# A change to a kernel

A Trainium2 kernel in raw Bass. Each change is traced through the code before it is run; then its result is given, and at the end why.

## The inputs

From the reference program:

~~~python
kernel_name = 'mk_conv_preact_d4_conv_nhwc192_991a51'
~~~

The reference program's inputs, by name, type and shape:

~~~text
x: float32 [8, 64, 64, 192]
L0_conv_cpe1_w: float32 [192, 1, 3, 3]
L0_conv_cpe1_b: float32 [192]
L0_conv_ln1_w: float32 [192]
L0_conv_ln1_b: float32 [192]
L0_conv_in_proj_w: float32 [902, 192]
L0_conv_conv1d_w: float32 [512, 4]
L0_conv_conv1d_b: float32 [512]
L0_conv_dt_bias: float32 [6]
L0_conv_A_log: float32 [6]
L0_conv_D_skip: float32 [6]
L0_conv_rms_w: float32 [384]
L0_conv_out_proj_w: float32 [192, 384]
L0_conv_cpe2_w: float32 [192, 1, 3, 3]
L0_conv_cpe2_b: float32 [192]
L0_conv_ln2_w: float32 [192]
L0_conv_ln2_b: float32 [192]
L0_conv_fc1_w: float32 [768, 192]
L0_conv_fc1_b: float32 [768]
L0_conv_fc2_w: float32 [192, 768]
L0_conv_fc2_b: float32 [192]
L1_conv_in_proj_w: float32 [768, 192]
L1_conv_conv_w: float32 [384, 1, 3, 3]
L1_conv_conv_b: float32 [384]
L1_conv_x_proj_weight: float32 [4, 44, 384]
L1_conv_dt_projs_weight: float32 [4, 384, 12]
L1_conv_dt_projs_bias: float32 [4, 384]
L1_conv_A_logs: float32 [1536, 16]
L1_conv_Ds: float32 [1536]
L1_conv_out_norm_w: float32 [384]
L1_conv_out_norm_b: float32 [384]
L1_conv_out_proj_w: float32 [192, 384]
L2_conv_w: float32 [3, 3, 1, 192]
L2_conv_b: float32 [192]
L3_conv_w: float32 [3, 3, 1, 192]
L3_conv_b: float32 [192]
~~~

## The kernel

This version passes the check below. Parts that the changes do not touch are left out, as marked.

~~~python
from contextlib import ExitStack
import concourse.bass as bass
from concourse import mybir
F32 = mybir.dt.float32
BF16 = mybir.dt.bfloat16
ALU = mybir.AluOpType
ACT = mybir.ActivationFunctionType
B, H, W, C = 8, 64, 64, 192
L = H * W
P = 96
NH = C // P
GROUP = 6
T = 512
NT = L // T
# ... lines 15 to 17 left out
HEADS, HD, DS = 6, 64, 64
# ... lines 19 to 23 left out
NP = N2 + 1
MLP = 4 * C
NM = MLP // 128
CENTRE = 4
AHEAD = 4
PE_TAPS = (CENTRE, 3, 5, 1)
TWO, ONE, WIDE = dict(beside=(7, 1), pe_share=(0, 3, 3, 3, 3, 3, 3, 3)), dict(beside=(7,), pe_share=(0, 3, 3, 4, 4, 3, 3, 4)), dict(beside=(7, 1), pe_share=(0, 3, 3, 3, 3, 3, 3, 3, 3, 3, 3, 3))
SLOT = L
# ... lines 32 to 35 left out
def window(tap, r0, r1):
    dy, dx = tap // 3 - 1, tap % 3 - 1
    ya, yb = max(r0, -dy), min(r1, H - dy)
    xa, xb = max(0, -dx), min(W, W - dx)
    return (ya, yb, xa, xb), (ya + dy, yb + dy, xa + dx, xb + dx)
class Stage:
    held, turn = None, 0
    def __init__(self, nc, *names, repeats=False):
        self.nc, self.names, self.repeats, self.stack = nc, names, repeats, ExitStack()
    def __enter__(self):
        Stage.turn = 1 - Stage.turn
        self.sems = [self.stack.enter_context(self.nc.semaphore(f"{n}_{'ab'[Stage.turn]}")) for n in self.names]
        return self.sems
    def __exit__(self, *e):
        if e[0] is None:
            numbers = sorted(s.num for s in self.sems)
            first = 0
            for i in range(1, len(numbers) + 1):
                if i == len(numbers) or numbers[i] != numbers[i - 1] + 1:
                    self.nc.gpsimd.sem_clear(range(numbers[first], numbers[i - 1] + 1))
                    first = i
            if self.repeats:
                self.nc.all_engine_barrier()
        if Stage.held is not None:
            Stage.held.close()
        Stage.held = self.stack
class Chip:
    def __init__(self, nc, ctx):
# ... lines 64 to 66 left out
        self.arena = sb("arena", [128, SLOTS * SLOT + EXTRA])
        self.ps = ctx.enter_context(nc.psum_tensor("ps", [128, 8, T], F32))
        self.ident = sb("ident", [128, 128])
# ... lines 70 to 73 left out
        self.gn_mean = sb("gn_mean", [P, NH])
        self.gn_rstd = sb("gn_rstd", [P, NH])
# ... lines 76 to 81 left out
    def slots(self, first, n, parts=128):
        return self.arena[0:parts, first * SLOT:(first + n) * SLOT].rearrange("p (t l) -> p t l", t=n)
    def start(self, slot):
        self.top = slot * SLOT
    def take(self, *shape, parts=128):
        n = 1
        for x in shape:
            n *= x
        a = self.arena[0:parts, self.top:self.top + n]
        self.top += n
        assert self.top <= SLOTS * SLOT + EXTRA, self.top
        if len(shape) == 2:
            return a.rearrange("p (a b) -> p a b", a=shape[0])
        if len(shape) == 3:
            return a.rearrange("p (a b c) -> p a b c", a=shape[0], b=shape[1])
        return a
def constants(m):
    nc = m.nc
    with Stage(nc, "filled", "cut", "grouped") as (filled, cut, grouped), nc.Block() as block:
        @block.gpsimd
        def _(pool):
            nc.gpsimd.memset(m.ident[:, :], 0.0).then_inc(filled, 1)
            nc.gpsimd.memset(m.sel[:, :], 0.0).then_inc(filled, 1)
            nc.gpsimd.memset(m.eps[:, :], 1e-5)
            pool.wait_ge(filled, 2)
            nc.gpsimd.affine_select(out=m.ident[:, :], in_=m.ident[:, :], compare_op=ALU.not_equal, fill=1.0,
                                    base=0, pattern=[[-1, 128]], channel_multiplier=1)
            for i in range(3):
                nc.gpsimd.affine_select(out=m.sel[:, :], in_=m.sel[:, :], compare_op=ALU.not_equal, fill=1.0,
                                        base=-32 * i, pattern=[[-1, 32]], channel_multiplier=1).then_inc(cut, 1)
                pool.wait_ge(cut, i + 1)
            nc.gpsimd.memset(m.group[:, :], 1.0 / GROUP).then_inc(grouped, 1)
            g3 = m.group[:, :].rearrange("p (g c) -> p g c", c=GROUP)
            for i, (base, step) in enumerate(((0, 1), (GROUP - 1, -1))):
                pool.wait_ge(grouped, i + 1)
                nc.gpsimd.affine_select(out=g3, in_=g3, compare_op=ALU.is_ge, fill=0.0, base=base,
                                        pattern=[[-GROUP * step, P // GROUP], [0, GROUP]], channel_multiplier=step).then_inc(grouped, 1)
def bring(m, sp, brought, loads):
    with m.nc.allow_non_contiguous_dma(reason="columns of small vectors"):
        for dst, src in loads:
            sp.dma_start(dst, src).then_inc(brought, 16)
    if loads:
# ... lines 124 to 148 stand in the diff
            def link(ins):
                nonlocal n
                n += 1
# ... lines 152 to 159 stand in the diff
                    link(ins)
                link(nc.vector.bn_aggr(mv[:, h, :], m.gn_stats[:, h, :]))
            nc.vector.tensor_copy(dev, mv[:, :, 0]).then_inc(stats_done, 1)
            dve.wait_ge(mean_mm, 1)
            link(nc.vector.tensor_copy(m.gn_mean[:, :], m.ps[0:P, 0, 0:NH]))
            link(nc.vector.tensor_tensor(dev, dev, m.gn_mean[:, :], ALU.subtract))
            link(nc.vector.tensor_tensor(dev, dev, dev, ALU.mult))
            nc.vector.tensor_tensor(dev, dev, mv[:, :, 1], ALU.add).then_inc(var_in, 1)
            dve.wait_ge(var_mm, 1)
# ... lines 169 to 181 stand in the diff
            nc.tensor.matmul(m.ps[0:P, 0, 0:NH], m.group[:, :], dev, start=True, stop=True).then_inc(mean_mm, 1)
            pe.wait_ge(var_in, 1)
            nc.tensor.matmul(m.ps[0:P, 1, 0:NH], m.group[:, :], dev, start=True, stop=True).then_inc(var_mm, 1)
class Taps:
    NAMES = ("taps_loaded", "centre")
    def __init__(self, m, n, parts, weight, bias, own=False, slot=SLOTS, side=None):
        self.m, self.n, self.parts, self.weight, self.bias, self.own = m, n, parts, weight, bias, own
        m.start(slot)
        self.w = m.take(n, 9, parts=parts)
        self.b = m.take(n, parts=parts)
        self.diag = m.take(n * len(PE_TAPS), parts, parts=parts)
        self.side = m.slots(side, 2, parts).rearrange("p a (b c l) -> p (a b) c l", b=2, c=2) if side is not None else None
    def sync(self, sp, loaded):
        nc = self.m.nc
# ... lines 196 to 201 stand in the diff
        if self.own:
            nc.gpsimd.tensor_scalar(w[:, :, 4:5], w[:, :, 4:5], 1.0, None, ALU.add).then_inc(centre, 1)
            pool.wait_ge(centre, 1)
        for t in range(self.n):
            for i, tap in enumerate(PE_TAPS):
                nc.gpsimd.tensor_scalar(self.diag[:, t * len(PE_TAPS) + i, :], self.m.ident[0:self.parts, 0:self.parts],
                                        w[:, t, tap:tap + 1], None, ALU.mult)
def conv3x3(m, src, dst, taps, residual=None, silu=False, out=None, loads=(), beside=(), pe_share=()):
    nc, n, parts = m.nc, taps.n, taps.parts
    w, bcol, diag = taps.w, taps.b, taps.diag
    steps = [(t, r) for t in range(n) for r in range(0, H, ROWS)]
    src4 = src.rearrange("p t (h w) -> p t h w", w=W)
    last = len(steps) - 1
    side = taps.side
    def pe_taps(i):
        return PE_TAPS[:pe_share[i]]
    def dve_taps(i):
        own = [tap for tap in range(9) if tap not in pe_taps(i) and tap not in beside]
        return own if i else [CENTRE] + [tap for tap in own if tap != CENTRE]
# ... lines 221 to 224 left out
    for group in groups:
        count += 2 * len(dve_taps(group[0][0]))
        for piece, (i, _) in enumerate(group):
            tapped_all[i] = count - 1 + piece
    def rows(v, t, r):
        return v[:, t, r * W:(r + ROWS) * W]
    def moved(i, tap):
        t, r = steps[i]
        (ya, yb, _, _), (sa, _, _, _) = window(tap, r, r + ROWS)
        return t, ya, yb - ya, sa
    def banks(i):
        return m.ps[0:parts, (2 * i) % 8:(2 * i) % 8 + 2, :]
    own = len(beside)
    with Stage(nc, "taps_mm", "taken", "tapped", "side_done", "filled", "gathered", "side_added", "silu_out", "stored", "brought") as (
# ... lines 239 to 250 stand in the diff
            def gather(i):
                n, (t, r) = gathers * i, steps[i]
                whole_side = side[:, i % AHEAD, 0, :]
                for j, tap in enumerate(beside):
                    t, ya, height, _ = moved(i, tap)
                    pool.wait_ge(side_done, own * i + j + 1)
                    if j == 0 and height < ROWS:
                        nc.gpsimd.memset(whole_side[:, height * W:], 0.0).then_inc(filled, 1)
                        pool.wait_ge(filled, t + 1)
                    if j:
                        part = whole_side[:, (ya - r) * W:(ya - r + height) * W]
                        nc.gpsimd.tensor_tensor(part, part, side[:, i % AHEAD, j, 0:height * W], ALU.add).then_inc(gathered, 1)
                if residual is not None:
                    if own > 1:
                        pool.wait_ge(gathered, n + own - 1)
                    nc.gpsimd.tensor_tensor(whole_side, whole_side, rows(residual, t, r), ALU.add).then_inc(gathered, 1)
            if own:
                gather(0)
                for i, (t, r) in enumerate(steps):
# ... lines 270 to 274 left out
                    nc.gpsimd.tensor_tensor(rows(dst, t, r), rows(dst, t, r), side[:, i % AHEAD, 0, :], ALU.add).then_inc(side_added, 1)
            elif residual is not None:
                for i, (t, r) in enumerate(steps):
                    pool.wait_ge(taken, i + 1)
                    nc.gpsimd.tensor_tensor(rows(dst, t, r), rows(dst, t, r), rows(residual, t, r), ALU.add).then_inc(side_added, 1)
        @block.tensor
        def _(pe):
            for i in range(1, len(steps)):
                t, r = steps[i]
                if i >= 4:
                    pe.wait_ge(taken, i - 3)
                for half in range(2):
                    r0 = r + half * ROWS // 2
                    acc = m.ps[0:parts, (2 * i + half) % 8, :].rearrange("p (h w) -> p h w", w=W)
                    for j, tap in enumerate(pe_taps(i)):
                        (ya, yb, xa, xb), (sa, sb_, ca, cb) = window(tap, r0, r0 + ROWS // 2)
                        ins = nc.tensor.matmul(acc[:, ya - r0:yb - r0, xa:xb], diag[:, t * len(PE_TAPS) + j, :],
                                               src4[:, t, sa:sb_, ca:cb], start=(j == 0), stop=(j == len(pe_taps(i)) - 1))
                ins.then_inc(taps_mm, 1)
        @block.scalar
        def _(act):
            def products(i):
                if i >= AHEAD and own:
                    act.wait_ge(side_added, i - AHEAD + 1)
                for j, tap in enumerate(beside):
                    t, _, height, sa = moved(i, tap)
                    nc.scalar.activation(side[:, i % AHEAD, j, 0:height * W], src[:, t, sa * W:(sa + height) * W], ACT.Copy,
                                         scale=w[:, t, tap:tap + 1]).then_inc(side_done, 1)
            def through_silu(i):
                t, r = steps[i]
                act.wait_ge(side_added, i + 1)
                nc.scalar.activation(rows(dst, t, r), rows(dst, t, r), ACT.Silu).then_inc(silu_out, 1)
            for i in range(AHEAD):
                products(i)
            for i, (t, r) in enumerate(steps):
                act.wait_ge(tapped, tapped_all[i])
                nc.scalar.activation(rows(dst, t, r).rearrange("p (a b) -> p a b", a=2), banks(i),
                                     ACT.Silu if silu and not own else ACT.Identity, bias=bcol[:, t:t + 1]).then_inc(taken, 1)
                if silu and own and i >= 2:
# ... lines 314 to 316 left out
            if silu and own:
# ... lines 318 to 320 left out
        def _(dve):
            before = 0
            for group in groups:
                for j in range(len(dve_taps(group[0][0]))):
                    for piece, (i, half) in enumerate(group):
                        t, tap = steps[i][0], dve_taps(i)[j]
                        r, height = steps[i][1], ROWS
                        if half is not None:
                            r, height = r + half * ROWS // 2, ROWS // 2
                        if j:
                            dve.wait_ge(tapped, before + 2 * j - 1 + piece)
                        elif i:
                            dve.wait_ge(taps_mm, i)
                        acc = banks(i).rearrange("p a (h w) -> p (a h) w", w=W)
                        (ya, yb, xa, xb), (sa, sb_, ca, cb) = window(tap, r, r + height)
                        o = acc[:, ya - steps[i][1]:yb - steps[i][1], xa:xb]
                        x, wcol = src4[:, t, sa:sb_, ca:cb], w[:, t, tap:tap + 1]
                        if i == 0 and j == 0:
                            ins = nc.vector.tensor_scalar(o, x, wcol, None, ALU.mult)
                        else:
                            ins = nc.vector.scalar_tensor_tensor(o, x, wcol, o, ALU.mult, ALU.add)
                        ins.then_inc(tapped, 1)
                before += 2 * len(dve_taps(group[0][0]))
class LayerNorm:
    NAMES = ("ln_summed", "ln_mean", "ln_centred", "ln_squared", "ln_sq_summed", "ln_var", "ln_log", "ln_rstd", "ln_scaled",
             "ln_out")
    def __init__(self, m, n, parts, wcol, bcol, which=""):
        self.m, self.n, self.parts, self.wcol, self.bcol, self.which = m, n, parts, wcol, bcol, which
# ... lines 349 to 353 left out
        self.names = [self.key(x) for x in self.NAMES]
# ... lines 355 to 390 left out
    def dve_scale(self, dve, s, k=0):
# ... lines 392 to 394 left out
        for t in range(self.n):
            nc.vector.tensor_tensor(self.xc[:, t, :], self.xc[:, t, :], self.rstd, ALU.mult).then_inc(s[self.key("ln_scaled")], 1)
# ... lines 397 to 401 left out
    def act_rstd(self, act, s, bank, k=0):
        nc, ps = self.m.nc, self.m.ps
        act.wait_ge(s[self.key("ln_var")], k + 1)
        nc.scalar.activation(self.rstd, ps[0:self.parts, bank, :], ACT.Ln, bias=self.m.eps[0:self.parts, :]).then_inc(
            s[self.key("ln_log")], 1)
        act.wait_ge(s[self.key("ln_log")], k + 1)
        nc.scalar.activation(self.rstd, self.rstd, ACT.Exp, scale=-0.5).then_inc(s[self.key("ln_rstd")], 1)
    def act_out(self, act, s, out, k=0):
        nc = self.m.nc
        for t in range(self.n):
            act.wait_ge(s[self.key("ln_scaled")], self.n * k + t + 1)
            nc.scalar.activation(out[:, t, :], self.xc[:, t, :], ACT.Identity, scale=self.wcol[:, t:t + 1],
                                 bias=self.bcol[:, t:t + 1]).then_inc(s[self.key("ln_out")], 1)
def columns(vector, parts):
    return vector.rearrange("(t p) -> p t", p=parts)
def mlp_weights(m, a):
# ... lines 418 to 422 left out
    loads = [(w1, a["fc1_w"].rearrange("(t p) o -> p t o", p=P)), (w2, a["fc2_w"].rearrange("(t p) o -> p t o", p=128)),
             (b1, columns(a["fc1_b"], 128)), (cols[:, 0, :], columns(a["ln2_w"], P)),
             (cols[:, 1, :], columns(a["ln2_b"], P)), (cols[:, 2, :], columns(a["fc2_b"], P))]
    return (w1, w2, b1, cols), loads
def mlp(m, x2, x, weights):
# ... lines 428 to 458 left out
    def norm_vector(dve, at, i, step):
        if step == "centre":
# ... lines 461 to 480 left out
    def first_scalar(act, at, i, step, o):
# ... lines 482 to 485 left out
        nc.scalar.activation(g[i % 2][:, o, :], m.ps[:, FC1 + u % 4, :], ACT.Gelu, bias=b1[:, o:o + 1]).then_inc(at["gelu_done"], 1)
# ... lines 487 to 494 left out
    def second_vector(dve, at, i, step, c):
        n = i * NH + c
        blk = tokens(x, i)[:, c, :]
        if step == "residual":
# ... lines 499 to 506 left out
    def at_step(s, eng, at, *three):
# ... lines 508 to 512 left out
        return [bound(s - 2 + i, do) for i, do in enumerate(three)]
    with Stage(nc, *names) as sems, nc.Block() as block:
        at = dict(zip(names, sems))
        @block.scalar
        def _(act):
            for s in range(NT + 2):
                first, norm = at_step(s, act, at, None, first_scalar, norm_scalar)[1:]
                norm("square")
                first("gelu", 0)
                first("gelu", 1)
                first("gelu", 2)
                first("gelu", 3)
                first("gelu", 4)
                first("gelu", 5)
                nc.scalar.preload_act_table_set(LN_EXP)
                norm("rstd")
                norm("norm")
        @block.tensor
        def _(pe):
            for s in range(NT + 2):
                second, first, norm = at_step(s, pe, at, second_tensor, first_tensor, norm_tensor)
                second("fc2", 0)
                norm("mean")
                first("fc1", 0)
                first("fc1", 1)
                first("fc1", 2)
                first("fc1", 3)
                first("fc1", 4)
                norm("var")
                first("fc1", 5)
                second("fc2", 1)
        @block.vector
        def _(dve):
            ln.constants().then_inc(at["filled"], 1)
            for s in range(NT + 2):
                second, first, norm = at_step(s, dve, at, second_vector, None, norm_vector)
                second("residual", 0)
                norm("centre")
                second("add", 0)
                norm("scale")
                second("residual", 1)
                second("add", 1)
        @block.gpsimd
        def _(pool):
            for s in range(NT + 2):
                norm = at_step(s, pool, at, None, None, norm_gpsimd)[2]
                norm("sum")
                norm("squares")
def ssd_weights(m, a):
# ... lines 562 to 567 left out
    loads = [(w["zdt"][:, :, 0:D2], in_w[:, :, 0:D2]), (w["zdt"][:, :, D2:DIN0], in_w[:, :, 2 * D2 + 2 * DS:]),
# ... lines 569 to 575 left out
    return w, loads
def ssd(m, xs, weights, taps):
# ... lines 578 to 580 left out
    after = m.take(Q)
# ... lines 582 to 602 left out
    xb = m.take(NP, 3 + T)
# ... lines 604 to 608 left out
    with Stage(nc, "filled", "negated", *Taps.NAMES) as (filled, negated, taps_loaded, centre), nc.Block() as block:
        @block.sync
        def _(sp):
            taps.sync(sp, taps_loaded)
        @block.vector
        def _(dve):
            ln.constants()
            nc.vector.memset(xb[:, :, 0:3], 0.0)
        @block.scalar
        def _(act):
            nc.scalar.activation(neg_a, neg_a, ACT.Exp).then_inc(negated, 1)
            act.wait_ge(negated, 1)
            nc.scalar.mul(neg_a, neg_a, -1.0)
            for t in range(N2):
                nc.scalar.activation(w_out[:, t, :], w_out[:, t, :], ACT.Copy, scale=rms[:, t:t + 1])
        @block.gpsimd
        def _(pool):
            nc.gpsimd.memset(upto, 1.0).then_inc(filled, 1)
            nc.gpsimd.memset(after, 1.0).then_inc(filled, 1)
            nc.gpsimd.memset(ones, 1.0)
            nc.gpsimd.memset(state, 0.0)
            pool.wait_ge(filled, 2)
            nc.gpsimd.affine_select(out=upto, in_=upto, compare_op=ALU.is_ge, fill=0.0, base=0,
                                    pattern=[[1, Q]], channel_multiplier=-1)
            nc.gpsimd.affine_select(out=after, in_=after, compare_op=ALU.is_gt, fill=0.0, base=0,
                                    pattern=[[-1, Q]], channel_multiplier=1)
            taps.gpsimd(pool, taps_loaded, centre)
# ... lines 636 to 642 left out
    nth = {j: n for n, j in enumerate(ORDER)}
    by_dve = [j for j in ORDER if j]
    names = ("zdt_mm", "zdt_in", "xbc_mm", "xbc_in", "conv_first", "conv_tap", "conv_pool", "kept_pool", "kept_dve", "dt_in", "dt_step",
# ... lines 646 to 648 left out
             "skipped") + LayerNorm.NAMES
# ... lines 650 to 654 left out
    def front_scalar(act, at, b, step, q=None):
        xbc, zdt = xbc_of[b % 2], zdt_of[b % 2]
        if step == "zdt":
# ... lines 658 to 661 left out
            nc.scalar.copy(zdt[:, q, :], m.ps[:, bank(b + 1, ZDT[q]), 0:DIN0]).then_inc(at["zdt_in"], 1)
        elif step == "dt":
# ... lines 664 to 668 left out
            nc.scalar.activation(dtw, dte, ACT.Identity, bias=1.0).then_inc(at["dt_step"], 1)
            act.wait_ge(at["dt_step"], 4 * b + 3)
            nc.scalar.activation(dtl, dtw, ACT.Ln).then_inc(at["dt_step"], 1)
        elif step == "xbc":
# ... lines 673 to 678 left out
            nc.scalar.copy(xb[:, q, 3:], m.ps[:, bank(b + 1, XBC[nth[q]]), :]).then_inc(at["xbc_in"], 1)
# ... lines 680 to 682 left out
            nc.scalar.activation(xbc[:, q, :], xb[:, q, 0:T], ACT.Copy, scale=cw[:, q, 0:1]).then_inc(at["conv_first"], 1)
# ... lines 684 to 687 left out
        elif step == "silu":
# ... lines 689 to 691 left out
            for j in ORDER:
# ... lines 693 to 696 left out
                if j < BC:
                    ins = nc.scalar.activation(xbc[:, j, :], xbc[:, j, :], ACT.Silu, bias=cb[:, j:j + 1])
                else:
                    nc.scalar.activation(xbc[0:DS, BC, :], xbc[0:DS, BC, :], ACT.Silu, bias=cb[0:DS, BC:BC + 1])
                    ins = nc.scalar.activation(xbc[0:DS, BC + 1, :], xbc[DS:128, BC, :], ACT.Silu, bias=cb[DS:128, BC:BC + 1])
            ins.then_inc(at["silu_out"], 1)
    def front_tensor(pe, at, b, step, q=None):
# ... lines 704 to 732 left out
        elif step == "sums":
            pe.wait_ge(at["da_done"], b + 1)
            pe.wait_ge(at["xbc_in"], NP * b + 3)
            for j, lhs in enumerate((upto, after, ones)):
# ... lines 737 to 739 left out
    def front_vector(dve, at, b, step, q=None):
# ... lines 741 to 747 left out
        elif step == "dt":
# ... lines 749 to 755 left out
            nc.vector.tensor_tensor(da_of[b % 2], dt_of[b % 2].rearrange("p (q h) -> p q h", q=NQ),
                                    neg_a.rearrange("p (o h) -> p o h", o=1).broadcast_to([128, NQ, HEADS]),
                                    ALU.mult).then_inc(at["da_done"], 1)
        elif step == "conv":
# ... lines 760 to 762 left out
            for k in range(1, 4):
                if k > 1:
                    dve.wait_ge(at["conv_tap"], before + k - 1)
                nc.vector.scalar_tensor_tensor(xbc[:, q, :], xb[:, q, k:k + T], cw[:, q, k:k + 1], xbc[:, q, :],
                                               ALU.mult, ALU.add).then_inc(at["conv_tap"], 1)
            nc.vector.tensor_copy(xb[:, q, 0:3], xb[:, q, T:T + 3]).then_inc(at["kept_dve"], 1)
    def front_gpsimd(pool, at, b):
        xbc = xbc_of[b % 2]
        pool.wait_ge(at["conv_first"], NP * b + 1)
        for k in range(1, 4):
            if k > 1 or b:
                pool.wait_ge(at["conv_pool"], 6 * b + 2 * (k - 1))
            nc.gpsimd.tensor_tensor(product, xb[:, 0, k:k + T], cw[:, 0, k:k + 1].broadcast_to([128, T]),
                                    ALU.mult).then_inc(at["conv_pool"], 1)
            pool.wait_ge(at["conv_pool"], 6 * b + 2 * k - 1)
            nc.gpsimd.tensor_tensor(xbc[:, 0, :], xbc[:, 0, :], product, ALU.add).then_inc(at["conv_pool"], 1)
        nc.gpsimd.tensor_copy(xb[:, 0, 0:3], xb[:, 0, T:T + 3]).then_inc(at["kept_pool"], 1)
    def back_scalar(act, at, b, step, q=None):
        n = NQ * b + (q or 0)
        if step == "tok":
# ... lines 783 to 785 left out
            nc.scalar.copy(xtok[:, q, :], m.ps[:, q % 2, 0:D2 + DS]).then_inc(at["tok_out"], 1)
# ... lines 787 to 793 left out
        elif step == "rms":
            act.wait_ge(at["squared"], NQ * (b + 1))
            nc.scalar.activation(ss, ss, ACT.Ln, scale=1.0 / D2, bias=m.eps[:, :]).then_inc(at["rms_log"], 1)
# ... lines 797 to 799 left out
            for q in range(NQ):
                nc.scalar.activation(y[:, q, :], y[:, q, :], ACT.Copy, scale=ss[:, q:q + 1]).then_inc(at["y_normed"], 1)
    def back_tensor(pe, at, b, step, q=None):
        xbc, n = xbc_of[b % 2], NQ * b + (q or 0)
        if step == "tok":
# ... lines 805 to 813 left out
            for j, w in enumerate((128, 128, 128, DS)):
                ins = nc.tensor.transpose(m.ps[:, q % 2, offs[j]:offs[j] + w], xbc[0:w, j, q * Q:(q + 1) * Q],
                                          m.ident[0:w, 0:w])
# ... lines 817 to 847 left out
    def back_vector(dve, at, b, step, q=None):
        zdt, dt, dec = zdt_of[b % 2], dt_of[b % 2], dec_of[b % 2]
        n = NQ * b + q
        if step == "xdt":
# ... lines 852 to 854 left out
            nc.vector.tensor_tensor(by_head(xdt[:, q, :]), by_head(xtok[:, q, 0:D2]),
                                    heads(dt[:, q * HEADS:(q + 1) * HEADS]), ALU.mult).then_inc(at["xdt_done"], 1)
# ... lines 857 to 861 left out
            nc.vector.tensor_tensor(by_head(xdl[:, q, :]), by_head(xdt[:, q, :]), heads(dec[:, 1, q, :]),
                                    ALU.mult).then_inc(at["xdl_done"], 1)
        elif step == "score":
            dve.wait_ge(at["cb_mm"], n + 1)
            nc.vector.tensor_tensor(cbm[:, q % 2, :], m.ps[:, 0, 0:Q], upto, ALU.mult).then_inc(at["cbm_done"], 1)
# ... lines 867 to 869 left out
            nc.vector.tensor_tensor(e3, e3, cbm[:, q % 2, :].rearrange("p (o i) -> p o i", o=1).broadcast_to([128, HEADS, Q]),
                                    ALU.mult).then_inc(at["scored_done"], 1)
# ... lines 872 to 874 left out
            nc.vector.tensor_tensor(by_head(state), by_head(state), heads(dec[0:DS, 2, q, :]), ALU.mult).then_inc(at["state_decayed"], 1)
            if q == 0 and b:
                dve.wait_ge(at["yt_mm"], N2 * b)
            nc.vector.tensor_tensor(by_head(y[:, q, :]), by_head(m.ps[:, INTER, 0:D2]), heads(dec[:, 0, q, :]),
                                    ALU.mult).then_inc(at["y_inter"], 1)
# ... lines 880 to 882 left out
        elif step == "y":
# ... lines 884 to 891 left out
            nc.vector.tensor_tensor(yq, yq, zdt[:, q, 0:D2], ALU.mult).then_inc(at["y_gated"], 1)
    def tail_scalar(act, at, b, step):
        for t in range(N2):
            act.wait_ge(at["yt_mm"], N2 * b + t + 1)
            nc.scalar.copy(yt[:, t, :], m.ps[:, 2 + t, :]).then_inc(at["yt_out"], 1)
# ... lines 897 to 915 left out
    def back_gpsimd(pool, at, b, step, q):
        n = NQ * b + q
        if step == "decays":
# ... lines 919 to 921 left out
            nc.gpsimd.tensor_tensor(r[:, q % 2, :].rearrange("p (h i) -> p h i", h=HEADS),
                                    upto.rearrange("p (o i) -> p o i", o=1).broadcast_to([128, HEADS, Q]),
                                    heads(da_of[b % 2][:, q, :], Q), ALU.mult).then_inc(at["r_done"], 1)
        elif step == "skip":
            pool.wait_ge(at["xdt_done"], n + 1)
            nc.gpsimd.tensor_tensor(by_head(xtok[:, q, 0:D2]), by_head(xtok[:, q, 0:D2]), heads(skip), ALU.mult).then_inc(at["skipped"], 1)
# ... lines 928 to 966 left out
    with Stage(nc, *names) as sems, nc.Block() as block:
# ... lines 968 to 1032 left out
        def _(dve):
            for s in range(NT + 3):
                tail, back, front, norm = at_step(s, dve, at, tail_vector, back_vector, front_vector, norm_vector)
                norm("centre")
                back("xdt", 0)
                back("xdt", 1)
                back("xdt", 2)
                back("xdt", 3)
                norm("scale")
                tail("out")
                back("score", 0)
                back("score", 1)
                back("y", 0)
                back("score", 2)
                back("y", 1)
                back("score", 3)
                front("dt_in")
                back("y", 2)
                back("y", 3)
                front("dt")
                front("conv", 3)
                front("conv", 1)
                front("conv", 2)
        @block.gpsimd
        def _(pool):
            norm_gpsimd(pool, at, 0, "sum")
            for s in range(NT + 3):
                back, front, norm, ahead = at_step(s, pool, at, None, back_gpsimd, front_gpsimd, norm_gpsimd, norm_gpsimd)[1:]
                back("decays", 0)
                norm("squares")
                back("skip", 0)
                ahead("sum")
                back("decays", 1)
                back("skip", 1)
                back("skip", 2)
                front()
                back("decays", 2)
                back("decays", 3)
                back("skip", 3)
def project(m, xn, xa, w, x, x1):
    nc = m.nc
    with Stage(nc, "proj_mm", "act_taken", "dve_taken", "stored") as (proj_mm, act_taken, dve_taken, stored), nc.Block() as block:
        steps = [(i, c) for i in range(NT) for c in range(N2)]
        @block.sync
        def _(sp):
            for h in range(NH):
                sp.dma_start(x1[:, h, :], x[:, h, :]).then_inc(stored, 16)
            sp.wait_ge(stored, 16 * NH)
        @block.tensor
        def _(pe):
            for n, (i, c) in enumerate(steps):
                if n >= 8:
                    pe.wait_ge(dve_taken if n % 2 else act_taken, n // 2 - 3)
                for t in range(NH):
                    ins = nc.tensor.matmul(m.ps[:, n % 8, :], w[:, t, c * 128:(c + 1) * 128], xn[:, t, i * T:(i + 1) * T],
                                           start=(t == 0), stop=(t == NH - 1))
                ins.then_inc(proj_mm, 1)
        @block.scalar
        def _(act):
            for n, (i, c) in enumerate(steps):
                if n % 2 == 0:
                    act.wait_ge(proj_mm, n + 1)
                    nc.scalar.copy(xa[:, c, i * T:(i + 1) * T], m.ps[:, n % 8, :]).then_inc(act_taken, 1)
        @block.vector
        def _(dve):
            for n, (i, c) in enumerate(steps):
                if n % 2:
                    dve.wait_ge(proj_mm, n + 1)
                    nc.vector.tensor_copy(xa[:, c, i * T:(i + 1) * T], m.ps[:, n % 8, :]).then_inc(dve_taken, 1)
# ... lines 1102 to 1114 left out
def scan_weights(m, a):
# ... lines 1116 to 1124 left out
    loads = []
    for k in range(K4):
        src = xw[:, k, :].rearrange("(t p) c -> p t c", p=128)
# ... lines 1128 to 1135 left out
def selective_scan(m, xc, y, weights, rows):
# ... lines 1137 to 1155 left out
    parts = m.take(T, parts=P).bitcast(BF16).rearrange("p (a b) -> p a b", a=2)
# ... lines 1157 to 1159 left out
    IN, CB, AH = 3, 6, 7
# ... lines 1161 to 1189 left out
    with Stage(nc, *names) as sems, nc.Block() as block:
        at = dict(zip(names, sems))
        @block.vector
        def _(dve):
            def scan(b, n, t):
# ... lines 1195 to 1215 left out
                nc.vector.tensor_tensor_scan(flip(states(b, n, t)), flip(decays), flip(adds),
                                             carry[:, k, N2 * n + t:N2 * n + t + 1], ALU.mult, ALU.add).then_inc(at["scanned"], 1)
            def times_c(b, n):
# ... lines 1219 to 1226 left out
                nc.vector.tensor_tensor(out, out, each, ALU.mult).then_inc(at["hc_ready"], 1)
# ... lines 1228 to 1312 left out
        def _(pe):
# ... lines 1314 to 1372 left out
            def take_old(b, t):
# ... lines 1374 to 1380 left out
                else:
                    nc.tensor.matmul(shaped(b, m.ps[:, t, :]), m.ident[:, :], block_of(b, y, t), start=True, stop=False)
            def add_up(b, n, t):
# ... lines 1384 to 1389 left out
                nc.tensor.matmul(m.ps[:, t, :], m.ident[:, :], states(b, n, t), start=False,
# ... lines 1391 to 1487 left out
        def _(act):
            def high(b):
# ... lines 1490 to 1494 left out
                nc.scalar.copy(parts[0:P, b % 2, :], m.ps[0:P, AH, :]).then_inc(at["hi_out"], 1)
            def keep_rows(b):
# ... lines 1497 to 1502 left out
                nc.scalar.copy(xd[0:P + DTR, :], m.ps[0:P + DTR, AH, :]).then_inc(at["xd_out"], 1)
            def middle(b):
# ... lines 1505 to 1509 left out
                nc.scalar.copy(mid[0:P, :], rest[0:P, :]).then_inc(at["mid_out"], 1)
            def middle_row(b):
# ... lines 1512 to 1514 left out
                nc.scalar.copy(parts[32:64, b % 2, :], rest[32:64, :]).then_inc(at["parts_out"], 1)
            def low_row(b):
# ... lines 1517 to 1519 left out
                nc.scalar.copy(parts[64:96, b % 2, :], low[64:96, :]).then_inc(at["parts_out"], 1)
            def softplus(b, t, j):
# ... lines 1522 to 1525 left out
                bias, e = dtb[:, b // NT, t:t + 1], m.ps[:, AH, :]
                if j == 0:
                    act.wait_ge(at["dl_mm"], u + 1)
                    ins = nc.scalar.activation(delta[:, b % 2, t, :], e, ACT.Relu, bias=bias)
                elif j == 1:
                    ins = nc.scalar.activation(e, e, ACT.Abs, bias=bias)
# ... lines 1532 to 1534 left out
                elif j == 3:
# ... lines 1536 to 1538 left out
                    ins = nc.scalar.activation(sp_w, e, ACT.Identity, bias=1.0)
# ... lines 1540 to 1545 left out
            def take_turned(b, j):
# ... lines 1547 to 1549 left out
                if j < 0:
                    if b > 1:
                        act.wait_ge(at["scaled_out"], N4 * len(TURNED) * (b - 1))
                    ins = nc.scalar.copy(b_cols[:, b % 2, :, :], m.ps[:, AH, 0:N4 * NS].rearrange("p (j n) -> p j n", n=NS))
                else:
                    if b:
                        act.wait_ge(at["scaled_out"], N4 * len(TURNED) * b)
                    ins = nc.scalar.copy(turned[:, j, :], m.ps[:, AH, 0:D2])
# ... lines 1558 to 1576 left out
            def scale(b, n, j):
# ... lines 1578 to 1584 left out
                nc.scalar.activation(scaled[:, j, :], turned[:, j, :], ACT.Copy,
                                     scale=b_cols[:, b % 2, j, n:n + 1]).then_inc(at["scaled_out"], 1)
            def save(b, n):
# ... lines 1588 to 1592 left out
                nc.scalar.copy(carry[:, k, N2 * n:N2 * (n + 1)], three(hs[:, g % HS, :])[:, :, last]).then_inc(at["saved"], 1)
            def give_y(b, t):
# ... lines 1595 to 1597 left out
                nc.scalar.copy(block_of(b, y, t), shaped(b, m.ps[:, t, :])).then_inc(at["y_out"], 1)
# ... lines 1599 to 1601 left out
            for t in range(N2):
                nc.scalar.activation(skip[:, t, :], m.ident[:, :], ACT.Copy, scale=dsk[:, 0, t:t + 1]).then_inc(at["skip_out"], 1)
# ... lines 1604 to 1732 left out
        def _(pool):
            def times_b(b, n):
# ... lines 1735 to 1743 left out
                nc.gpsimd.tensor_tensor(three(dbu[:, no % DB, :]), du[:, b % 2, :, :], each, ALU.mult).then_inc(at["db_ready"], 1)
            def times_c(b, n):
# ... lines 1746 to 1752 left out
                nc.gpsimd.tensor_tensor(out, out, each, ALU.mult).then_inc(at["hp_ready"], 1)
# ... lines 1754 to 1760 left out
            def softplus(b, t, j):
# ... lines 1762 to 1768 left out
                else:
# ... lines 1770 to 1772 left out
                    else:
                        ins = nc.gpsimd.tensor_tensor(shaped(b, du[:, b % 2, t, :]), shaped(b, delta[:, b % 2, t, :]),
                                                      block_of(b, xc, t), ALU.mult)
# ... lines 1776 to 1806 left out
        def _(sp):
            def keep(b):
# ... lines 1809 to 1836 left out
            for b in range(-1, BLOCKS + 1):
# ... lines 1838 to 1841 left out
                keep(ahead)
# ... lines 1843 to 1861 left out
def finish_scan(m, y, x, x1, a):
# ... lines 1863 to 1902 left out
    def norm_vector(dve, at, i, step):
        if step == "centre":
# ... lines 1905 to 1909 left out
        elif step == "xn":
# ... lines 1911 to 1913 left out
            for t in range(NH):
                nc.vector.tensor_scalar(xn[i % 2][:, t, :], tokens(x, i)[:, t, :], m.gn_mean[:, t:t + 1],
                                        m.gn_rstd[:, t:t + 1], ALU.subtract, ALU.mult).then_inc(at["xn_done"], 1)
# ... lines 1917 to 1949 left out
    def out_gpsimd(pool, at, i, step, t):
        pool.wait_ge(at["ln_out"], N2 * i + t + 1)
        pool.wait_ge(at["z_out"], N2 * i + t + 1)
        nc.gpsimd.tensor_tensor(h[i % 2][:, t, :], h[i % 2][:, t, :], sz[i % 2][:, t, :], ALU.mult).then_inc(at["gated"], 1)
# ... lines 1954 to 1960 left out
    def at_step(s, eng, at, *two):
# ... lines 1962 to 1966 left out
        return [bound(s - 1 + i, do) for i, do in enumerate(two)]
    with Stage(nc, *names) as sems, nc.Block() as block:
        at = dict(zip(names, sems))
        @block.sync
        def _(sp):
            with nc.allow_non_contiguous_dma(reason="columns of small vectors"):
                sp.dma_start(tokens(x, 0), tokens(x1, 0)).then_inc(at[X_IN[0]], 16)
                sp.dma_start(wz, a["in_proj_w"].rearrange("(t p) o -> p t o", p=P)[:, :, D2:]).then_inc(at["wz_in"], 16)
                sp.dma_start(cols[:, 0, :], columns(a["out_norm_w"], 128)).then_inc(at["cols_in"], 16)
                sp.dma_start(cols[:, 1, :], columns(a["out_norm_b"], 128)).then_inc(at["cols_in"], 16)
                sp.dma_start(wo, a["out_proj_w"].rearrange("(t p) o -> p t o", p=128)).then_inc(at["wo_in"], 16)
                for i in range(1, NT):
                    sp.dma_start(tokens(x, i), tokens(x1, i)).then_inc(at[X_IN[i]], 16)
        @block.scalar
        def _(act):
            for s in range(NT + 1):
                out, norm = at_step(s, act, at, out_scalar, norm_scalar)
                out("silu", 0)
                norm("square")
                out("silu", 1)
                out("silu", 2)
                nc.scalar.preload_act_table_set(LN_EXP)
                norm("rstd")
                norm("norm")
        @block.tensor
        def _(pe):
            for s in range(NT + 1):
                out, norm = at_step(s, pe, at, out_tensor, norm_tensor)
                norm("mean")
                out("z", 0)
                out("z", 1)
                out("z", 2)
                norm("var")
                out("out", 0)
                out("out", 1)
        @block.vector
        def _(dve):
            ln.constants().then_inc(at["filled"], 1)
            for s in range(NT + 1):
                out, norm = at_step(s, dve, at, out_vector, norm_vector)
                norm("xn")
                norm("centre")
                out("add", 0)
                norm("scale")
                out("add", 1)
        @block.gpsimd
        def _(pool):
            for s in range(NT + 1):
                out, norm = at_step(s, pool, at, out_gpsimd, norm_gpsimd)
                norm("sum")
                out("gate", 0)
                norm("squares")
                out("gate", 1)
                out("gate", 2)
def layers(nc, x, out, x1, rows, l0, l1, l2, l3, samples=B):
    with ExitStack() as ctx:
        m = Chip(nc, ctx)
# ... lines 2024 to 2035 stand in the diff
            ssd(m, s45, weights, taps_2)
            weights, loads = mlp_weights(m, l0)
            conv3x3(m, s45, s23, taps_2, loads=loads, **TWO)
            mlp(m, s23, s01, weights)
            taps = Taps(m, N2, 128, l1["conv_w"], l1["conv_b"], slot=8, side=2)
            m.start(7)
            w_in = m.take(NH, D2, parts=P)
            group_norm(m, s01, s23, taps, loads=[(w_in, l1["in_proj_w"].rearrange("(t p) o -> p t o", p=P)[:, :, 0:D2])],
                       have_stats=True)
            xa, xc, y = m.slots(4, N2), m.slots(9, N2), m.slots(6, N2)
            project(m, s23, xa, w_in, s01, x1v)
            weights, loads = scan_weights(m, l1)
            conv3x3(m, xa, xc, taps, silu=True, loads=loads, **WIDE)
            selective_scan(m, xc, y, weights, rows)
            finish_scan(m, y, s01, x1v, l1)
            taps = Taps(m, NH, P, l2["w"], l2["b"], side=10)
            group_norm(m, s01, s23, taps, have_stats=True)
# ... lines 2053 to 2059 stand in the diff
                 "rms_w", "out_proj_w", "cpe2_w", "cpe2_b", "ln2_w", "ln2_b", "fc1_w", "fc1_b", "fc2_w", "fc2_b"),
    "L1_conv_": ("in_proj_w", "conv_w", "conv_b", "x_proj_w", "dt_w", "dt_b", "A_logs", "Ds", "out_norm_w", "out_norm_b",
                 "out_proj_w"),
    "L2_conv_": ("w", "b"),
    "L3_conv_": ("w", "b"),
}
RENAMED = {"x_proj_w": "x_proj_weight", "dt_w": "dt_projs_weight", "dt_b": "dt_projs_bias"}
def laid_out(name, v):
    import numpy as np
# ... lines 2069 to 2074 stand in the diff
        v = v.reshape(-1, 9)
    elif name == "w":
        v = v.reshape(9, C).T
    elif name in ("x_proj_w", "dt_w"):
        v = v.transpose(2, 0, 1)
    return np.ascontiguousarray(v)
def program(nc, arrays, samples=B):
    def dram(name, v):
        return nc.dram_tensor(name, v.shape, mybir.dt.from_np(v.dtype), kind="ExternalInput").ap()
    x = dram("x", arrays["x"])
    params = [{n: dram(prefix + n, arrays[prefix + n]) for n in names} for prefix, names in LAYER_INS.items()]
    out = nc.dram_tensor("out", (samples, C, L), F32, kind="ExternalOutput").ap()
    x1 = nc.dram_tensor("x1", (C, L), F32, kind="Internal").ap()
# ... lines 2088 to 2100 left out
~~~

## The check

Each version is built for the chip and then run in the instruction-level simulator with its race detector on. The run must end, and the outputs must be finite and agree with the reference within bounds. A version can fail by a data race, a semaphore race, a deadlock, NaN or inf, wrong values, a read of memory that it has not written, or a refusal by the build. The simulator fills memory that was never written with NaN and refuses most reads of bytes that still belong to an earlier tile.

## Change 1, to the kernel above

~~~diff
--- before.py
+++ after.py
@@ -124,25 +124,20 @@
         sp.wait_ge(brought, 16 * len(loads))
 def block_stats(m, x, half, i):
     return m.nc.vector.bn_stats(m.gn_stats[:, half, bass.ds(i * 6, 6)], x)
-def group_norm(m, src, dst, taps, load=None, loads=(), have_stats=False):
+def group_norm(m, src, dst, taps, loads=(), have_stats=False):
     nc = m.nc
     m.start(10)
     mv = m.take(NH, 2, parts=P)
     dev = m.take(NH, parts=P)
-    names = ("loaded_0", "loaded_1", "stats_done", "mean_mm", "var_in", "var_mm", "chain", "rstd_in", "rstd_out",
-             "brought") + Taps.NAMES
-    with Stage(nc, *names) as (*loaded, stats_done, mean_mm, var_in, var_mm, chain, rstd_in, rstd_out, brought,
+    shift = m.take(NH, parts=P)
+    cut = L // 4
+    names = ("stats_done", "mean_mm", "var_in", "var_mm", "chain", "rstd_in", "rstd_out", "shift_done", "brought") + Taps.NAMES
+    with Stage(nc, *names) as (stats_done, mean_mm, var_in, var_mm, chain, rstd_in, rstd_out, shift_done, brought,
                                taps_loaded, centre), nc.Block() as block:
         @block.sync
         def _(sp):
-            for h in range(NH):
-                if load is not None:
-                    sp.dma_start(src[:, h, :], load[:, h, :]).then_inc(loaded[h], 16)
             taps.sync(sp, taps_loaded)
             bring(m, sp, brought, loads)
-        @block.gpsimd
-        def _(pool):
-            taps.gpsimd(pool, taps_loaded, centre)
         @block.vector
         def _(dve):
             n = 0
@@ -152,8 +147,6 @@
                 ins.then_inc(chain, 1)
                 dve.wait_ge(chain, n)
             for h in range(NH):
-                if load is not None:
-                    dve.wait_ge(loaded[h], 16)
                 if not have_stats:
                     for i in range(NT):
                         ins = block_stats(m, src[:, h, i * T:(i + 1) * T], h, i)
@@ -169,13 +162,17 @@
             nc.vector.tensor_scalar(m.gn_rstd[:, :], m.ps[0:P, 1, 0:NH], 1e-5, None, ALU.add).then_inc(rstd_in, 1)
             dve.wait_ge(rstd_out, 1)
             link(nc.vector.reciprocal(m.gn_rstd[:, :], m.gn_rstd[:, :]))
-            for h in range(NH):
-                nc.vector.tensor_scalar(dst[:, h, :], src[:, h, :], m.gn_mean[:, h:h + 1], m.gn_rstd[:, h:h + 1],
+            nc.vector.scalar_tensor_tensor(shift, m.gn_mean[:, :], -1.0, m.gn_rstd[:, :], ALU.mult, ALU.mult).then_inc(shift_done, 1)
+            for h, end in ((0, L), (1, cut)):
+                nc.vector.tensor_scalar(dst[:, h, 0:end], src[:, h, 0:end], m.gn_mean[:, h:h + 1], m.gn_rstd[:, h:h + 1],
                                         ALU.subtract, ALU.mult)
         @block.scalar
         def _(act):
             act.wait_ge(rstd_in, 1)
             nc.scalar.activation(m.gn_rstd[:, :], m.gn_rstd[:, :], ACT.Sqrt).then_inc(rstd_out, 1)
+            act.wait_ge(shift_done, 1)
+            nc.scalar.activation(dst[:, 1, cut:], src[:, 1, cut:], ACT.Identity, scale=m.gn_rstd[:, 1:2], bias=shift[:, 1:2])
+            taps.scalar(act, taps_loaded, centre)
         @block.tensor
         def _(pe):
             pe.wait_ge(stats_done, 1)
@@ -196,6 +193,16 @@
         sp.dma_start(self.w, self.weight.rearrange("(t p) k -> p t k", p=self.parts)).then_inc(loaded, 16)
         with nc.allow_non_contiguous_dma(reason="a few words a partition"):
             sp.dma_start(self.b, columns(self.bias, self.parts)).then_inc(loaded, 16)
+    def scalar(self, act, loaded, centre):
+        nc, w = self.m.nc, self.w
+        act.wait_ge(loaded, 32)
+        if self.own:
+            nc.scalar.activation(w[:, :, 4:5], w[:, :, 4:5], ACT.Identity, bias=1.0).then_inc(centre, 1)
+            act.wait_ge(centre, 1)
+        for t in range(self.n):
+            for i, tap in enumerate(PE_TAPS):
+                nc.scalar.activation(self.diag[:, t * len(PE_TAPS) + i, :], self.m.ident[0:self.parts, 0:self.parts], ACT.Copy,
+                                     scale=w[:, t, tap:tap + 1])
     def gpsimd(self, pool, loaded, centre):
         nc, w = self.m.nc, self.w
         pool.wait_ge(loaded, 32)
@@ -239,12 +246,16 @@
             taps_mm, taken, tapped, side_done, filled, gathered, side_added, silu_out, stored, brought), nc.Block() as block:
         @block.sync
         def _(sp):
-            bring(m, sp, brought, loads)
             if out is not None:
+                for to, of in loads:
+                    sp.dma_start(to, of).then_inc(brought, 16)
                 for i, (t, r) in enumerate(steps):
                     sp.wait_ge(side_added, i + 1)
                     sp.dma_start(rows(out, t, r), rows(dst, t, r)).then_inc(stored, 16)
+                sp.wait_ge(brought, 16 * len(loads))
                 sp.wait_ge(stored, 16 * len(steps))
+            else:
+                bring(m, sp, brought, loads)
         @block.gpsimd
         def _(pool):
             gathers = max(own - 1, 0) + (residual is not None)
@@ -2024,12 +2035,18 @@
         Stage.held = None
         constants(m)
         x1v = x1.rearrange("(t p) l -> p t l", p=P)
+        xin = m.slots(0, NH, P)
+        with Stage(nc, "first_in") as (first_in,), nc.Block() as block:
+            @block.sync
+            def _(sp):
+                sp.dma_start(xin, x[0].rearrange("(t p) l -> p t l", p=P)).then_inc(first_in, 16)
+                sp.wait_ge(first_in, 16)
         with nc.Fori(0, samples) as b:
-            xb = x[bass.ds(b, 1)].rearrange("a (t p) l -> p (a t) l", p=P)
+            x_next = x[bass.ds(b + 1, 1)].rearrange("a (t p) l -> p (a t) l", p=P)
             ob = out[bass.ds(b, 1)].rearrange("a (t p) l -> p (a t) l", p=P)
             s01, s23, s45 = m.slots(0, NH, P), m.slots(2, NH, P), m.slots(4, NH, P)
             taps = Taps(m, NH, P, l0["cpe1_w"], l0["cpe1_b"], own=True, side=10)
-            group_norm(m, s01, s23, taps, load=xb)
+            group_norm(m, xin, s23, taps)
             taps_2 = Taps(m, NH, P, l0["cpe2_w"], l0["cpe2_b"], own=True, side=10)
             weights, loads = ssd_weights(m, l0)
             conv3x3(m, s23, s45, taps, loads=loads, **TWO)
@@ -2053,7 +2070,7 @@
             conv3x3(m, s23, s45, taps, residual=s01, **ONE)
             taps = Taps(m, NH, P, l3["w"], l3["b"], side=10)
             group_norm(m, s45, s23, taps)
-            conv3x3(m, s23, s01, taps, residual=s45, out=ob, **ONE)
+            conv3x3(m, s23, s01, taps, residual=s45, out=ob, loads=[(xin[:, h, :], x_next[:, h, :]) for h in range(NH)], **ONE)
             nc.all_engine_barrier()
 LAYER_INS = {
     "L0_conv_": ("cpe1_w", "cpe1_b", "ln1_w", "ln1_b", "in_proj_w", "conv1d_w", "conv1d_b", "dt_bias", "A_log", "D_skip",
@@ -2069,6 +2086,7 @@
     v = np.asarray(v)
     if name == "x":
         v = v.transpose(0, 3, 1, 2).reshape(v.shape[0], C, L)
+        v = np.concatenate([v, v[:1]])
     elif name in ("in_proj_w", "out_proj_w", "fc1_w", "fc2_w"):
         v = v.T
     elif name in ("cpe1_w", "cpe2_w", "conv_w"):
~~~

### Trace

1. The diff in order.
- `group_norm`: drops `load`, the `loaded_0/1` semaphores, their waits and the Pool block. It adds `shift` (NH = 2 words after `dev` in slot 10), `cut = L // 4 = 1024`, semaphore `shift_done`, a split of the normalisation between Vector and Scalar, and a call of `taps.scalar`.
- `Taps.scalar`: new; writes `w[:, :, 4:5]` and `diag` on Scalar, uses `taps_loaded` and `centre`.
- `conv3x3` sync block: when `out` is given, `loads` are issued before the stores and waited on afterwards.
- `layers`: `xin = m.slots(0, NH, P)`, a `first_in` stage before the loop, `x_next` at `b + 1`, and the last conv gets two loads into `xin`.
- `laid_out`: appends sample 0 to `x`.

2. Removed waits in `group_norm`. `dve.wait_ge(loaded[h], 16)` ordered `block_stats` after the load of slots 0 and 1. For trip 0 the replacement is `sp.wait_ge(first_in, 16)` in its own stage: one DMA, one increment of 16, and the block ends after SP has met it. For later trips it is `sp.wait_ge(brought, 16 * len(loads))` in the last conv, 32 for two DMAs, followed by `nc.all_engine_barrier()`. Arrival of the bytes before the next `group_norm` is therefore covered.

3. `shift`. Could Vector read stale operands for it? `gn_mean` was written through `link`, which increments `chain` and waits, and so was the `reciprocal` into `gn_rstd`. The `scalar_tensor_tensor` comes after both waits. Its operands are `[96, 2]` SBUF tensors plus the immediate -1.0, giving -mean * rstd. Legal and ordered.

4. The Scalar share. `act.wait_ge(shift_done, 1)` precedes the read of `shift[:, 1:2]` and `gn_rstd[:, 1:2]`. The increment is on the instruction that wrote `shift`, and `gn_rstd` was complete before that instruction issued. The result is rstd * x - mean * rstd, the same normalisation. Coverage: Vector writes h = 0 over 0:4096 and h = 1 over 0:1024; Scalar writes h = 1 over 1024:4096. Disjoint and complete. The source holds sample bytes no engine is writing at that time.

5. `Taps.scalar`. `taps.sync` makes two DMAs on `loaded`, one for `w`, one for `b`, so 32 means both landed. With `own`, the Identity with bias 1.0 on `w[:, :, 4:5]` increments `centre`, and `act.wait_ge(centre, 1)` precedes the diagonal writes. This handles the read after write on one engine; the Trainium skill says a same-engine read after write is not made safe by the pipeline flush on Vector, and here a semaphore is used. `ident` comes from `constants`, an earlier stage. `diag` rows written: n * 4, each once. `diag = ident * w` by a per-partition scale; values equal the Pool form. The `taps.gpsimd` path still used by `ssd` is untouched.

6. Space and overlap in slot 10. `mv` takes 4 words, `dev` 2, `shift` 2, within a slot of 4096 words. `side=10` shares these bytes, but only `conv3x3` writes `side`, in a later stage. No overlap in time.

7. `x_next` for the last trip. With samples = 8, b = 7 reads index 8. `np.concatenate([v, v[:1]])` makes `x` 9 samples long, and `dram("x", arrays["x"])` takes its shape from the array. In bounds.

8. `conv3x3` sync block. With `out` given, SP issues two DMAs at once, then for each step i waits on `side_added` and stores. Count check: `brought` reaches 32, `stored` 16 * len(steps). No wait precedes the first load. For the other convs `bring` runs as before. No cycle: loads wait on nothing.

9. Where do these loads land? `xin = m.slots(0, NH, P)` is `arena[0:96, 0:8192]`. In the loop `s01 = m.slots(0, NH, P)`, the identical bytes. The call is `conv3x3(m, s23, s01, taps, residual=s45, out=ob, loads=[(xin[:, h, :], x_next[:, h, :]) ...])`, so `dst` is `s01`: the load target and the conv's output buffer are the same slots 0 and 1. Is there anything that orders them?

10. Writers of `dst` in that conv: Scalar's `nc.scalar.activation(rows(dst, t, r)..., banks(i), ...)` after `act.wait_ge(tapped, tapped_all[i])`; Pool's `tensor_tensor(rows(dst, t, r), rows(dst, t, r), side..., ALU.add)`; reader: the store `sp.dma_start(rows(out, t, r), rows(dst, t, r))`. In the printed lines of the Scalar and Pool blocks no wait is on `brought`; the only wait on it is SP's, after the step loop. So the load of h = 0 writes `arena[0:96, 0:4096]` while Scalar at step 0 writes the first rows of that range, then Pool reads and rewrites them, and SP stores them.

11. Could the lines left out in Pool's loop close it? Those lines sit between `for i, ...` and the add into `dst`; a wait there would come after Scalar's write at step 0 or would not bind Scalar, whose printed step 0 runs straight from `products` to `tapped` and then writes. Two loads of 4096 words on 96 partitions each, about 1.5 MiB, take several microseconds; the overlap is with a write that waits only on `tapped`. Even if the load landed first in time, nothing orders it: the Scalar write does not wait for the DMA's semaphore, and the Trainium skill says completion of a DMA is known only from the full count.

12. Could the load be meant to happen after the stores? The stores come later on SP's queue; the loads are issued earlier, and DMAs on one queue are not ordered by issue, as the Trainium skill states. A late load would also replace results before the store; an early one would be overwritten, leaving the next trip normalising the previous output instead of sample b + 1. Either order gives wrong numbers as well, the early one since `group_norm(m, xin, ...)` needs the new sample in those bytes.

13. Weighing. Steps 2 to 8 close. Steps 9 to 12 leave an unordered write pair on slots 0 and 1, present in the first trip on every schedule, before any wrong value of a later sample could be compared. With the race detector on, the forecast is a data race between the prefetch DMA and the Scalar writes of the last conv's `dst`; wrong values would follow behind it.

Verdict before the run: it fails with a data race (chance of passing: 3 in 100).

### Result

The version failed with a data race.

~~~text
RaceCondition: Single-core race (core 0)
WRITE(arena) without proper synchronization with prior op WRITE(arena) that updates brought_b to 16, but this WRITE only waited on brought_b >= 0 since its last clear or decrement (8 increments before that are not counted). The prior op is SDMA packets on HWDGE queue of SP (qSPDynamicHW) engines 0,1,2,3,4,5,6,7,8,9,10,11,12,13,14,15 (#653 on engine 0).
Prior Instruction I-38265 :  SP DMACopy out=[dt.float32@arena_set:[[52224, 96], [1, 4096]], R64[SP_bcreg0_lo:SP_bcreg0_hi]] in=[dt.float32@x_set:R[SP_tmp_38263][[4096, 96], [1, 4096]], R64[SP_bcreg0_lo:SP_bcreg0_hi]] queue=qSPDynamicHW mode=Copy oob_is_err=True cce_op=AluOpType.bypass single_packet=False ant_dge_precooked=True  update:S[brought_b]+=16
Current Instruction I-38428 : ACT Activation wait:S[tapped_b]>=16 out=[dt.float32@arena_set:[[52224, 96], [1, 1024]]] in=[dt.float32@ps_set:[[4096, 96], [1, 1024]], dt.float32@arena_set+49170:[[52224, 96], [1, 1]], 1, 0] func=ActivationFunctionType.Identity  update:S[taken_b]++1
~~~

## Trying a fix

Steps 9 to 11 found it: I-38265 is the prefetch on `brought_b`, I-38428 Scalar's unguarded step-0 write, both from arena word 0. The prefetch needs slots idle in the last conv, 6 and 7; `s01` must still receive the sample, since `mlp` likely adds onto it.

~~~diff
--- before.py
+++ after.py
@@ -2036,5 +2036,5 @@
         constants(m)
         x1v = x1.rearrange("(t p) l -> p t l", p=P)
-        xin = m.slots(0, NH, P)
+        xin = m.slots(6, NH, P)
         with Stage(nc, "first_in") as (first_in,), nc.Block() as block:
             @block.sync
@@ -2043,9 +2043,10 @@
                 sp.wait_ge(first_in, 16)
         with nc.Fori(0, samples) as b:
+            xb = x[bass.ds(b, 1)].rearrange("a (t p) l -> p (a t) l", p=P)
             x_next = x[bass.ds(b + 1, 1)].rearrange("a (t p) l -> p (a t) l", p=P)
             ob = out[bass.ds(b, 1)].rearrange("a (t p) l -> p (a t) l", p=P)
             s01, s23, s45 = m.slots(0, NH, P), m.slots(2, NH, P), m.slots(4, NH, P)
             taps = Taps(m, NH, P, l0["cpe1_w"], l0["cpe1_b"], own=True, side=10)
-            group_norm(m, xin, s23, taps)
+            group_norm(m, xin, s23, taps, loads=[(s01[:, h, :], xb[:, h, :]) for h in range(NH)])
             taps_2 = Taps(m, NH, P, l0["cpe2_w"], l0["cpe2_b"], own=True, side=10)
             weights, loads = ssd_weights(m, l0)
~~~

The last conv touches slots 0 to 5, its side buffer in 10 and 11, and taps from word 49152, so slots 6 and 7 are free. The first normalisation reads them before later stages reuse them. Its block loads the same sample into `s01` and waits for `brought` at 32, with no other user of `s01` there. Left-out lines and a fault behind the first race remain the risk, a modest one. Chance of passing: 88 in 100.

The patched version passed the check.

The run confirms that with the prefetch in slots 6 and 7 and the `s01` load in `group_norm`, no other fault shows; the patched version was not run on a chip. It cures the fault. It gives up a single fetch: each sample is read from DRAM twice, and that block still waits for the second load, though its Vector work does not. That `mlp` adds onto `s01` rests on left-out lines, and no run tested that hunk alone.

## Why change 1 failed

The deciding rule is that two writers of the same bytes need an order between them, and a wait for a DMA's full count orders only the engine that makes it and what follows that wait. SP's wait on `brought` holds only SP, and Scalar waits on nothing in this block that follows it, so it cannot hold Scalar. The rule comes from the message; the Trainium skill's page on DMA agrees that data has landed only at the full semaphore count.

Before the change these bytes were loaded in `group_norm`, after the previous trip's closing barrier, and Vector waited on `loaded` before reading them.

A chip would be harmed: results written over landed words leave old output as the next sample (not run).

The trace in hindsight. The forecast was right. Steps 9 to 11 decided it, and they hold. The message names exactly that pair and settles the doubt about left-out lines in step 11, at least for this write. The wrong values named in steps 12 and 13 are a second consequence of the same overlap. No run shows them, and the patched version removes that overlap.

To carry over. When a load is moved ahead into an earlier phase, resolve its target to slots and compare them with every buffer that phase still reads or writes; where they meet, an order is needed. A wait at the end of the issuing queue does not order the writes that other engines make in the same block.
